# A change to a kernel

A Trainium2 kernel in raw Bass. Each change is traced through the code before it is run; then its result is given, and at the end why.

## The inputs

From the reference program:

~~~python
kernel_name = 'mk_adaln_attn_ffn_d2_seqx_r8_f1a274'
~~~

The reference program's inputs, by name, type and shape:

~~~text
x: float32 [4, 256, 256]
fside_BxSxS_0: float32 [4, 256, 256]
cond_512: float32 [4, 64]
L0_cond_w: float32 [256]
L0_cond_u: float32 [256]
L0_attn_Wq: float32 [256, 256]
L0_attn_Wk: float32 [256, 256]
L0_attn_Wv: float32 [256, 256]
L0_attn_Wo: float32 [256, 256]
L0_cond2_w: float32 [256]
L0_cond2_u: float32 [256]
L0_ffn_w1: float32 [1024, 256]
L0_ffn_g1: float32 [256]
L0_ffn_w2: float32 [1024, 256]
L0_ffn_g2: float32 [256]
L0_ffn_w3: float32 [256, 1024]
L0_ffn_g3: float32 [1024]
L1_cond_w: float32 [256]
L1_cond_u: float32 [256]
L1_attn_in_proj_w: float32 [1344, 256]
L1_attn_conv_w: float32 [768, 4]
L1_attn_conv_b: float32 [768]
L1_attn_dt_bias: float32 [64]
L1_attn_A_log: float32 [64]
L1_attn_D: float32 [64]
L1_attn_norm_w: float32 [512]
L1_attn_out_proj_w: float32 [256, 512]
L1_cond2_w: float32 [256]
L1_cond2_u: float32 [256]
L1_ffn_w_gate: float32 [8, 256]
L1_ffn_w1: float32 [8, 704, 256]
L1_ffn_w2: float32 [8, 256, 704]
L1_ffn_w3: float32 [8, 704, 256]
~~~

## The kernel

This version passes the check below. Parts that the changes do not touch are left out, as marked.

~~~python
import concourse.bass as bass
from concourse import mybir
from contextlib import ExitStack
from math import exp
P = 128
B, T, D = 4, 256, 256
N = B * T
CT = D // P
NT = N // P
HALF = 512
NCH = N // HALF
NH, HD = 16, 16
VW = 2 * HD
G4 = NH // 4
H = 1024
# ... lines 16 to 30 left out
E30 = exp(30.0)
MAGIC = 1.5 * 2.0 ** 23
def build(nc, a, arow, ypair, out):
# ... lines 34 to 40 left out
    with ExitStack() as ctx:
        def sb(name, shape, dt=F):
            return ctx.enter_context(nc.sbuf_tensor(name, shape, dt))
        def sem(name):
            return ctx.enter_context(nc.semaphore(name))
# ... lines 46 to 48 left out
        K = 1024
# ... lines 50 to 54 left out
        R = sb("R", [P, 4, NCH, CT * HALF])
# ... lines 56 to 67 left out
        wu = sb("wu", [P, 4, 2, CT])
# ... lines 69 to 83 left out
        cb = sb("cb", [P, B])
        ew = sb("ewx", [P, 4, CT])
        dec, omd, dq, rdq = (sb(n, [P, 4, CT, B]) for n in ("dec", "omd", "dq", "rdq"))
# ... lines 87 to 94 left out
        magic, half, mhalf = (sb(n, [P, 1]) for n in ("magic", "half", "mhalf"))
        ss3, msq3, root3, rms3, peak3, den3, oscale3, iscale3 = \
            (sb(n, [P, NT]) for n in ("ss3", "msq3", "root3", "rms3", "peak3", "den3", "oscale3", "iscale3"))
        def halves(o):
            return arena[:, o * K:(o + 2) * K].rearrange("p (a n) -> p a n", a=CT)
        fT, fc, ek, ekv = halves(0), halves(2), halves(4), halves(6)
        sums = [arena[:, w:w + K] for w in range(8 * K, 12 * K, K)]
        ekq, ekvq = arena[:, 12 * K:13 * K], sb("ekvq", [P, N])
# ... lines 103 to 108 stand in the diff
        zT = [arena[:, 17 * K + 512 * i:17 * K + 512 * (i + 1)] for i in range(2)]
        vv = arena[:, 18 * K:22 * K].rearrange("p (i h d) -> p i h d", i=NT, h=NH)
        pr = [arena[:, (22 + i) * K:(23 + i) * K].rearrange("p (j s) -> p j s", j=4) for i in range(2)]
# ... lines 112 to 118 left out
        gb = arena[:, 0:H]
        diagg = arena[:, K:K + 2 * CT * P].rearrange("p (a l n) -> p a l n", a=CT, l=2)
        FO = K + 2 * CT * P
        def ffn(k, words=K):
            return arena[:, FO + k:FO + k + words]
        def two(o, n):
            return [ffn(o + n * i, n) for i in range(2)]
        sqf = [ffn(c * K).rearrange("p (a n) -> p a n", a=CT) for c in range(2)]
        yq = [ffn((2 + l) * K).rearrange("p (a n) -> p a n", a=CT) for l in range(2)]
        xqT = [ffn((4 + l) * K).bitcast(BF).rearrange("p (a n) -> p a n", a=CT) for l in range(2)]
        hh, sw = two(6 * K, K), two(8 * K, 512)
        sq3 = ffn(9 * K)
        z3 = [ffn((10 + i) * K) for i in range(4)]
# ... lines 132 to 135 left out
        sg = R[:, 0:2].rearrange("p m c n -> p (m c n)").rearrange("p (i n) -> p i n", i=NT)
# ... lines 137 to 194 left out
        top = dmats[1][:, 512:512 + NT * NE].rearrange("p (i e) -> p i e", i=NT)
        tix = sb("tix", [P, NT, NE], U32)
        tixf = dmats[1][:, 576:576 + NT * NE].rearrange("p (i e) -> p i e", i=NT)
        oh = dmats[1][:, 384:384 + 2 * NT * NE].rearrange("p (s i e) -> p s i e", s=2, i=NT)
        mb = sb("mb", [P, NT, NE], BF)
        pick = dmats[1][:, 256:256 + 2 * NT * NE].rearrange("p (s i e) -> p s i e", s=2, i=NT)
# ... lines 201 to 206 left out
        here = dmats[0][:, 0:2 * NT * BLK].rearrange("p (s i b) -> p s i b", s=2, i=NT)
# ... lines 208 to 210 left out
        ble = dmats[1][:, 0:BLK * NE].rearrange("p (b e) -> p b e", b=BLK)
# ... lines 212 to 216 left out
        gid = sb("gid", [P, BLK], U32)
        PS = ctx.enter_context(nc.psum_tensor("PS", [P, 8, HALF], F))
# ... lines 219 to 225 stand in the diff
        ld_y = [sem(f"ld_y{i}") for i in range(4)]
        st_row = sem("st_row")
        st_y = sem("st_y")
        st_out = sem("st_out")
        NAMES = """dve_self act_self pool_self pe_cond act_cond dve_fmin act_euk dve_fc dve_den act_guess dve_R dve_scan
            act_wabs act_ek pe_wsum dve_winv act_tanh dve_tern act_exw act_atanh dve_ln act_sg dve_A pe_q pe_k pe_v
            act_q dve_k dve_v pe_sc dve_max act_exp pe_pt act_pt pe_z dve_zn pe_wo dve_x pe_at act_atok dve_xq pe_h
            act_sw dve_h act_ss3 pool_z3 dve_scale3 act_y3 dve_hq pe_hqt pe_o act_o pe_ot pe_gate act_gate pe_xbc
# ... lines 234 to 242 stand in the diff
            def done(ins, name=own):
                count[name] = count.get(name, 0) + 1
                ins.then_inc(S[name], 1)
                eng.wait_ge(S[name], count[name])
# ... lines 247 to 251 left out
        def _(sp):
            def load(dst, src, group):
                sp.dma_start(dst, src).then_inc(ld[group], 16)
            load(fT, a["fT"], "f")
            load(wu[:], a["wu"], "small")
            load(condT[:], a["condT"], "small")
            load(ones[:], a["ones"], "small")
            load(notfirst[:], a["notfirst"], "small")
            load(xT[:], a["xT"], "x")
            for w, n in enumerate(("w1T", "w2T", "w3T")):
                load(R[:, 1 + w].rearrange("p c n -> p (c n)"), a[n], "ffn")
            for n, m in (("ident", ident), ("negmask", negmaskf), ("ugt", ugt), ("tri", tri),
                         ("step", step), ("iota", iota)):
                load(m[:], a[n], "const")
            load(wqkv, a["wqkv"], "attn")
            load(wo, a["wo"], "attn")
            load(hmask[:], a["hmask"], "attn")
            for n, m in (("inproj", inproj), ("outproj", outproj), ("convw", convw), ("convb", convb), ("dtb", dtb),
                         ("alog", alog), ("dskip", dskip), ("normw", normw), ("wgate", wgate), ("gtf", gtf), ("lef", lef),
                         ("cmask", cmask)):
# ... lines 272 to 281 stand in the diff
                    .then_inc(st_row, 16)
            sp.wait_ge(S["pe_op"], NT)
            sp.wait_ge(S["dve_tab"], 1)
            for b in range(BLK):
                r = b % RING
                if b >= RING:
                    sp.wait_ge(S["pe_y"], b - RING + 1)
                if b == 1:
                    sp.wait_ge(ld_xin[0], 16)
                e = sp.value_load(tab[0:1, b:b + 1], min_val=0, max_val=NE - 1)
                we = a["moe"][bass.ds(e, 1), :, :].rearrange("e p n -> (e p) n")
                sp.dma_start(ring[:, r, 0:CT * UPW], we[:, 0:CT * UPW]).then_inc(ld_ring[r], 16)
                sp.dma_start(ring[:, r, CT * UPW:EW], we[:, CT * UPW:EW]).then_inc(ld_dn[r], 16)
            sp.wait_ge(st_y, 16 * BLK)
            for q in range(4):
                sp.dma_start(y01[:, 0, 2 * q:2 * q + 2, :], rows_of(0, q)).then_inc(ld_y[q], 16)
            for i in range(0, NT, 2):
                sp.wait_ge(S["dve_out"], i // 2 + 1)
                sp.dma_start(out[P * i:P * (i + 2), :].rearrange("(i p) n -> p i n", p=P), xtok[:, i:i + 2, :])\
                    .then_inc(st_out, 16)
            sp.wait_ge(st_out, 16 * NT // 2)
        @block.gpsimd
        def _(pool):
            done = chained(pool, "pool_self")
            pool.memset(vv[:, :, :, HD:VW], 0.0).then_inc(S["pool_pad"], 1)
            done(pool.memset(half[:], 0.5))
            done(pool.memset(mhalf[:], -0.5))
            pool.wait_ge(ld["gb"], 32)
            pool.wait_ge(ld["const"], 6 * 16)
            for ct in range(CT):
                for l in range(2):
                    last = pool.tensor_scalar(diagg[:, ct, l, :], ident[:], gcol[:, ct, l:l + 1], None, ALU.mult)
            last.then_inc(S["pool_diag"], 1)
            def roots(c):
                t = slice(4 * c, 4 * c + 4)
                pool.wait_ge(S["dve_msq"], c + 1)
                pool.tensor_tensor(root[:, t], msq[:, t], half[:].broadcast_to([P, 4]), ALU.pow).then_inc(S["pool_root"], 1)
                done(pool.tensor_tensor(rms1[:, t], msq[:, t], mhalf[:].broadcast_to([P, 4]), ALU.pow))
            def out_scales(c):
                t, four = slice(4 * c, 4 * c + 4), [P, 4, 2]
                pool.wait_ge(S["dve_den"], 8 + c + 1)
                done(pool.tensor_tensor(oscale[:, t, :], den[:, t, :], rms1[:, t].unsqueeze(2).broadcast_to(four), ALU.mult))
                pool.tensor_tensor(oscale[:, t, :], oscale[:, t, :], wat[:, 0:2].unsqueeze(1).broadcast_to(four), ALU.mult)\
                    .then_inc(S["pool_osc"], 1)
            def weighted(i):
                pool.wait_ge(S["dve_h"], 2 * i + 2)
                if i >= 4:
                    pool.wait_ge(S["act_y3"], i - 3)
                pool.tensor_tensor(z3[i % 4], hh[i % 2], gb, ALU.mult).then_inc(S["pool_z3"], 1)
            def roots3(p):
# ... lines 332 to 344 stand in the diff
            out_scales(1)
            for i in range(NT):
# ... lines 347 to 353 left out
            def steps(i):
                if i >= 2:
                    pool.wait_ge(S["pe_seg"], 4 * (i - 1))
                pool.tensor_tensor(stp[i % 2], dA[:, i, :].unsqueeze(2).broadcast_to([P, SH, Q]),
                                   step[:].unsqueeze(1).broadcast_to([P, SH, Q]), ALU.mult).then_inc(S["pool_stp"], 1)
            def masked_decay(i, half):
                pool.wait_ge(S["act_seg"], 4 * i + 2 * half + 2)
                pool.wait_ge(S["dve_tok"], i + 1)
                part = lm[i % 2][:, 32 * half:32 * half + 32, :]
                pool.tensor_tensor(part, part, gm[i % 2].unsqueeze(1).broadcast_to([P, 32, Q]), ALU.mult).then_inc(S["pool_m"], 1)
# ... lines 364 to 370 stand in the diff
            steps(1)
            masked_decay(0, 0)
# ... lines 373 to 394 left out
        def _(act):
# ... lines 396 to 402 left out
            act.wait_ge(ld["small"], 64)
            done(sc.activation(ew[:], wu[:, :, 0, :], ACT.Exp))
            sc.activation(ew[:], ew[:], ACT.Exp, scale=-1.0).then_inc(S["act_exw"], 1)
            def decay(i):
                m, c = divmod(i, 2)
                act.wait_ge(S["dve_dec"], 1)
                if i >= 2:
                    act.wait_ge(S["dve_scan"], 2 * (i - 1))
                for n in range(4):
                    ct, b = divmod(n, 2)
                    sc.activation(dmats[i % 2][:, n * T:(n + 1) * T], notfirst[:], ACT.Copy,
                                  scale=dec[:, m, ct, 2 * c + b:2 * c + b + 1]).then_inc(S["act_decay"], 1)
# ... lines 415 to 421 stand in the diff
                if i:
                    act.wait_ge(S["dve_scan"], 2 * i - 1 + w)
                for n in range(4):
                    ct, b = divmod(n, 2)
                    sc.activation(dst[:, n * T:(n + 1) * T], src[:, c, n * T:(n + 1) * T], ACT.Copy,
                                  scale=dq[:, m, ct, 2 * c + b:2 * c + b + 1]).then_inc(S[name], 1)
            for ct in range(CT):
                act.wait_ge(S["dve_fmin"], ct + 1)
                sc.activation(ek[:, ct, :], ek[:, ct, :], ACT.Exp).then_inc(S["act_ek"], 1)
                if ct == 0:
                    scaled_inputs(0, 0)
                decay(ct)
                if ct == 0:
                    scaled_inputs(0, 1)
            def bonus(i):
                m, c = divmod(i, 2)
                if i:
                    act.wait_ge(S["dve_num"], i)
                for ct in range(CT):
                    cols = slice(ct * HALF, (ct + 1) * HALF)
                    sc.activation(sums[0][:, cols], fT[:, c, cols], ACT.Exp, bias=wu[:, m, 1, ct:ct + 1])\
                        .then_inc(S["act_euk"], 1)
            def reciprocal_guess(i):
                db, df = sums[3], sums[2]
                act.wait_ge(S["dve_den"], i + 1)
                done(sc.activation(db, df, ACT.Relu, bias=tiny[:, 0:1]))
                done(sc.activation(db, db, ACT.Ln, bias=tiny[:, 1:2]))
                sc.activation(db, db, ACT.Exp, scale=-1.0).then_inc(S["act_guess"], 1)
            bonus(0)
            scaled_inputs(1, 0)
            reciprocal_guess(0)
            act.wait_ge(ld["ffn"], 48)
# ... lines 454 to 456 left out
            def sigmoid_x(m, c):
                act.wait_ge(ld["x"], 16)
# ... lines 459 to 465 left out
            for w in range(3):
                wv = R[:, 1 + w].rearrange("p c n -> p (c n)")
                sc.activation(wv, wv, ACT.Tanh, scale=winv[:, w:w + 1]).then_inc(S["act_tanh"], 1)
            sc.preload_act_table_set(LN_EXP)
            act.wait_ge(S["dve_ln"], 1)
            sc.activation(wat[:], wtmp[:], ACT.Ln).then_inc(S["act_atanh"], 1)
            bonus(1)
            scaled_inputs(1, 1)
            act.wait_ge(ld["attn"], 48)
            def queries(c):
                for mt in range(CT):
                    act.wait_ge(S["pe_q"], CT * c + mt + 1)
                    for e in range(2):
                        sc.activation(qT[e][:, c, mt, :], bank(mt), ACT.Copy, scale=hmask[:, e:e + 1]).then_inc(S["act_q"], 1)
            def pt_copy(u):
# ... lines 481 to 485 left out
                sc.activation(pt[u // 16][u % 2][:, 0:n], PSB[:, 4 * HALF:4 * HALF + n], ACT.Copy).then_inc(S["act_pt"], 1)
            def turned_sums(p):
                act.wait_ge(S["pe_r"], p + 1)
                sc.activation(rT[:, p % 2, :], PS[:, 6 + p % 2, 256:512], ACT.Copy).then_inc(S["act_rT"], 1)
            def weigh(u):
# ... lines 491 to 495 left out
                for j in range(4):
                    sc.activation(pr[u % 2][:, j, 0:n], PS[:, 2 * (u % 2) + j // 2, (j % 2) * 256:(j % 2) * 256 + n],
                                  ACT.Exp, bias=nmx[:, u % 2, j:j + 1],
# ... lines 499 to 514 stand in the diff
                    u = 16 * c + w
                    weigh(u)
                    if w:
# ... lines 518 to 524 stand in the diff
                pt_copy(16 * c + 15)
                if c:
                    sigmoid_x(1, 0)
# ... lines 528 to 533 left out
            for c in range(2):
                act.wait_ge(S["dve_A"], 3 + c)
                sc.activation(sqf[c], A[:, :, c * HALF:(c + 1) * HALF], ACT.Square).then_inc(S["act_sq"], 1)
            def silu(i):
                act.wait_ge(S["pool_osc"], i // 4 + 1)
                for k in (2 * i, 2 * i + 1):
# ... lines 540 to 542 left out
                    sc.activation(sw[k % 2], bank(2 * (k % 2)), ACT.Silu, scale=oscale[:, i, 0:1]).then_inc(S["act_sw"], 1)
# ... lines 544 to 546 left out
            def scaled(i):
                act.wait_ge(S["dve_scale3"], i // 2 + 1)
                if i >= 2:
                    act.wait_ge(S["dve_hq"], i - 1)
                sc.activation(y3[i % 2], z3[i % 4], ACT.Identity, scale=iscale3[:, i:i + 1], bias=magic[:])\
# ... lines 552 to 558 stand in the diff
                    .then_inc(S["act_o"], 1)
            for s in range(NT + 6):
                if s < NT:
# ... lines 562 to 573 left out
            act.wait_ge(ld["ssd"], 12 * 16)
            sc.preload_act_table_set(LN_EXP)
            done(sc.activation(anegb[:], alog[:], ACT.Exp), "act_exw")
            for k in range(XT):
                sc.activation(outproj[:, k, :], outproj[:, k, :], ACT.Copy, scale=normw[:, k:k + 1]).then_inc(S["act_opw"], 1)
# ... lines 579 to 581 left out
            done(sc.activation(soft, soft, ACT.Exp, scale=-1.0))
            sc.activation(soft, soft, ACT.Ln, bias=1.0).then_inc(S["act_sp2"], 1)
            def conv_start(n):
                act.wait_ge(S["pe_xbc"], 2 * n + 2)
                k, b = XBC_ORDER[n], XBC_BANK[n]
                done(sc.activation(xc[:, k, :], PSB[:, b * HALF:(b + 2) * HALF], ACT.Identity,
                                   scale=convw[:, k, 3:4], bias=convb[:, k:k + 1]), "act_cv")
            def decay_exp(n):
# ... lines 590 to 598 left out
                sc.activation(dst, src, ACT.Exp).then_inc(S["act_w"], 1)
# ... lines 600 to 617 left out
            def decays(i, q):
# ... lines 619 to 621 left out
                sc.activation(lm[i % 2][:, 16 * q:16 * q + 16, :].rearrange("p h t -> p (h t)"), bank(q % 2), ACT.Exp)\
                    .then_inc(S["act_seg"], 1)
            def state(i, c):
# ... lines 625 to 627 left out
                sc.activation(sst[:, c - 1, :], bank(4 + (c - 1) % 2), ACT.Copy).then_inc(S["act_s"], 1)
            def by_chunk(i):
# ... lines 630 to 632 left out
                for c in range(NC):
                    last = sc.activation(xbd[i % 2][:, :, c, :], xdt[i % 2].rearrange("p (h q) -> p h q", h=SH), ACT.Copy,
                                         scale=cmask[:, c:c + 1])
                last.then_inc(S["act_xbd"], 1)
            def turned(i):
# ... lines 638 to 641 left out
                sc.activation(hgT[i % 2].rearrange("p (l c t) -> p l c t", l=XT, c=NC), src, ACT.Copy)
                sc.activation(sqT[i % 2].rearrange("p (l c t) -> p l c t", l=XT, c=NC), src, ACT.Square).then_inc(S["act_hgt"], 1)
            def inverse_root(i):
                act.wait_ge(S["pe_op"], i + 1)
                if i >= 2:
# ... lines 647 to 655 stand in the diff
                    decays(i + 1, 0)
                    decays(i + 1, 1)
                state(i, 2)
                state(i, 3)
                if i + 1 < NT:
                    decays(i + 1, 2)
# ... lines 662 to 668 stand in the diff
                    inverse_root(i - 1)
                if i == NT - 2:
# ... lines 671 to 675 left out
            def token_rows(c):
                act.wait_ge(S["pe_at"], c + 5)
                sc.activation(rows[:, 4 * c:4 * c + 4, :], PSB[:, (4 + 2 * c) * HALF:(6 + 2 * c) * HALF].rearrange("p (i n) -> p i n", i=4),
                              ACT.Copy).then_inc(S["act_atok"], 1)
            def token_x(c):
                act.wait_ge(S["pe_xtok"], c + 1)
                sc.activation(xtok[:, 4 * c:4 * c + 4, :], PSB[:, (4 + 2 * c) * HALF:(6 + 2 * c) * HALF].rearrange("p (i n) -> p i n", i=4),
                              ACT.Copy).then_inc(S["act_xtok"], 1)
# ... lines 684 to 690 left out
            sc.activation(wt[:, 1, :], delta[:], ACT.Sigmoid, scale=-1.0).then_inc(S["act_xtok"], 1)
            sc.preload_act_table(ACT.Silu)
            def turned_block(b):
# ... lines 694 to 696 left out
                sc.activation(xbT[b % 2].rearrange("p k n -> p (k n)"), bank(6, 256), ACT.Copy).then_inc(S["act_xbt"], 1)
# ... lines 698 to 704 left out
            def result(b):
# ... lines 706 to 708 left out
                sc.activation(yb[b % YB], bank(7, 256), ACT.Copy).then_inc(S["act_y"], 1)
# ... lines 710 to 720 left out
            for i in range(NT):
                if i % 2 == 0:
                    act.wait_ge(ld_y[i // 2], 32)
                sc.activation(yw[:, i, :], y01[:, 1, i, :], ACT.Copy, scale=wt[:, 1, i:i + 1]).then_inc(S["act_yw"], 1)
        @block.vector
        def _(dve):
            done = chained(dve, "dve_self")
            v = nc.vector
            dve.wait_ge(ld["f"], 16)
            for ct in range(CT):
                done(v.tensor_scalar(ek[:, ct, :], fT[:, ct, :], 30.0, None, ALU.min), "dve_fmin")
            dve.wait_ge(S["act_exw"], 1)
            dve.wait_ge(S["act_cond"], 1)
            done(v.tensor_scalar(hf[:], tf[:], 0.5, 0.5, ALU.mult, ALU.add))
            done(v.tensor_scalar(cb[:], tf[:], 0.2, 0.8, ALU.mult, ALU.add))
            done(v.tensor_tensor(dec[:], ew[:].unsqueeze(3).broadcast_to([P, 4, CT, B]),
# ... lines 737 to 743 stand in the diff
            dve.wait_ge(ld["small"], 64)
            def tiles(w):
                return w.rearrange("p (a b t) -> p a b t", a=CT, b=B // NCH)
            def inputs(c):
                bs = slice(c * B // NCH, (c + 1) * B // NCH)
                done(v.tensor_tensor(tiles(fc[:, c, :]), tiles(fT[:, c, :]),
                                     cb[:, bs].unsqueeze(1).unsqueeze(3).broadcast_to([P, CT, B // NCH, T]), ALU.mult))
                dve.wait_ge(S["act_ek"], c + 1)
                done(v.tensor_tensor(ekv[:, c, :], ek[:, c, :], fc[:, c, :], ALU.mult), "dve_fc")
# ... lines 753 to 764 stand in the diff
                                              ALU.mult, ALU.add), "dve_scan")
                if k == 0:
                    dve.wait_ge(S["act_euk"], CT * (i + 1))
                    done(v.scalar_tensor_tensor(df, g, E30, df, ALU.min, ALU.add), "dve_den")
                if k == 3:
                    done(v.scalar_tensor_tensor(g, g, E30, fc[:, c, :], ALU.min, ALU.mult))
                    done(v.tensor_tensor(nf, nf, g, ALU.add), "dve_num")
                if k == 5:
                    dve.wait_ge(S["act_guess"], i + 1)
                    done(v.scalar_tensor_tensor(df, df, 1e-8, db, ALU.max, ALU.mult))
                    done(v.scalar_tensor_tensor(df, df, 2.0, db, ALU.subtract, ALU.mult))
                if k == 6:
                    done(v.scalar_tensor_tensor(R[:, m, c, :], nf, -1.0, df, ALU.mult, ALU.mult), "dve_R")
            def gate(m, c):
                dve.wait_ge(S["act_sg"], 2 * m + c + 1)
                a_ = A[:, :, c * HALF:(c + 1) * HALF]
                done(v.tensor_tensor(a_, a_, R[:, m, c, :].rearrange("p (a n) -> p a n", a=CT), ALU.mult), "dve_A")
            def ternary_scales():
                dve.wait_ge(S["pe_wsum"], 1)
                done(v.tensor_scalar(wsc[:], bank(6, 3), 1.0 / (D * H), None, ALU.mult))
                done(v.tensor_scalar(winv[:], wsc[:], 1e-8, None, ALU.add))
                done(v.reciprocal(winv[:], winv[:]), "dve_winv")
                done(v.tensor_scalar(wtmp[:], wsc[:], -1.0, 1.0, ALU.mult, ALU.add))
                done(v.reciprocal(wtmp[:], wtmp[:]))
                done(v.tensor_scalar(wsc[:], wsc[:], 1.0, None, ALU.add))
# ... lines 790 to 794 left out
            def values(c):
                for i in range(4 * c, 4 * c + 4):
                    dve.wait_ge(S["pe_v"], i + 1)
# ... lines 798 to 805 stand in the diff
            gate(0, 0)
# ... lines 807 to 812 stand in the diff
                                     ALU.add, ALU.subtract), "dve_tern")
            dve.wait_ge(ld["const"], 6 * 16)
# ... lines 815 to 820 left out
            def add_attention(i):
                dve.wait_ge(S["pe_wo"], i + 1)
                sl = xT[:, :, i * P:(i + 1) * P]
                done(v.tensor_tensor(sl, sl, PS[:, 7, 0:256].rearrange("p (a n) -> p a n", a=CT), ALU.add), "dve_x")
            def inverse_sums(p):
                dve.wait_ge(S["act_exp"], 8 * (p + 1))
                done(v.reciprocal(rinv[:, p % 2, :], esum[:, p % 2, :]), "dve_rinv")
            def normalise(p):
                dve.wait_ge(S["act_rT"], p + 1)
                o = 256 * (p % 2)
                done(v.tensor_tensor(zT[p // 2 % 2][:, o:o + 256], PS[:, 6 + p % 2, 0:256], rT[:, p % 2, :], ALU.mult), "dve_zn")
            def maxima(u):
# ... lines 833 to 835 left out
                    dve.wait_ge(S["act_exp"], 4 * (u - 1))
                src = PSB[:, 2 * (u % 2) * HALF:(2 * (u % 2) + 2) * HALF].rearrange("p (j s) -> p j s", j=4)
# ... lines 838 to 849 stand in the diff
                    if w % 2 and w >= 3:
                        inverse_sums(u // 2 - 1)
                    maxima(u)
                    if w % 2 == 0 and w >= 4:
                        normalise(u // 2 - 2)
                    if u in (1, 2, 3):
# ... lines 856 to 862 stand in the diff
                if c == 0:
                    gate_part(16)
# ... lines 865 to 875 left out
            def add_x(psum, mt, ch, name):
                sl = xT[:, mt, ch * HALF:(ch + 1) * HALF]
                done(v.tensor_tensor(sl, sl, psum, ALU.add), name)
            dve.wait_ge(S["act_atanh"], 1)
            done(v.tensor_scalar(wat[:], wat[:], 0.5 / 127.0, None, ALU.mult))
            dve.wait_ge(ld["gb"], 32)
# ... lines 882 to 885 left out
            def peaks(p):
                dve.wait_ge(S["pe_at"], p + 1)
                b = PEAK_BANK[p]
                done(v.tensor_reduce(peak[:, 2 * p:2 * p + 2, :], PS[:, b:b + 2, :].rearrange("p i (l n) -> p i l n", l=2), X,
                                     ALU.max, apply_absolute_value=True), "dve_peak")
            def mean_squares(c):
                dve.wait_ge(S["pe_ss"], c + 1)
                done(v.tensor_scalar(msq[:, 4 * c:4 * c + 4], PS[:, 4 + 3 * c, 0:4], 1.0 / D, 1e-8, ALU.mult, ALU.add), "dve_msq")
            def denominators(c):
                t = slice(4 * c, 4 * c + 4)
                dve.wait_ge(S["pool_root"], c + 1)
# ... lines 897 to 899 left out
            def quantised(c):
                cols = slice(c * HALF, (c + 1) * HALF)
                dve.wait_ge(S["pe_rows"], c + 1)
                for l in range(2):
                    for ct in range(CT):
                        done(v.scalar_tensor_tensor(yq[l][:, ct, :], A[:, ct, cols], g127[:, ct, l:l + 1],
                                                    bank(ROWS_BANK[c] + l), ALU.mult, ALU.mult))
                    done(v.tensor_scalar(xqT[l][:, :, cols], yq[l], MAGIC, MAGIC, ALU.add, ALU.subtract), "dve_xq")
# ... lines 908 to 917 left out
            def add_tok(i):
                dve.wait_ge(S["pe_ot"], i + 1)
                sl = xT[:, :, i * P:(i + 1) * P]
                done(v.tensor_tensor(sl, sl, PS[:, 7, 0:256].rearrange("p (a n) -> p a n", a=2), ALU.add), "dve_x")
            def products(i):
# ... lines 923 to 925 left out
                for k in (2 * i, 2 * i + 1):
                    dve.wait_ge(S["act_sw"], k + 1)
                    done(v.scalar_tensor_tensor(hh[i % 2][:, (k % 2) * HALF:(k % 2 + 1) * HALF], bank(2 * (k % 2) + 1),
                                                oscale[:, i, 1:2], sw[k % 2], ALU.mult, ALU.mult), "dve_h")
            def peaks3(i):
                dve.wait_ge(S["pool_z3"], i + 1)
# ... lines 932 to 938 stand in the diff
            def whole(i):
                dve.wait_ge(S["act_y3"], i + 1)
                if i >= 2:
                    dve.wait_ge(S["pe_hqt"], i - 1)
                done(v.tensor_scalar(hq[i % 2], y3[i % 2], MAGIC, None, ALU.subtract), "dve_hq")
            def turned_hidden(i):
# ... lines 945 to 947 left out
                done(v.tensor_copy(hqT[i % 2], PS[:, 5 + i % 2, :].bitcast(BF).rearrange("p (k n) -> p k n", k=HT)), "dve_hqt")
            dve.wait_ge(S["pool_osc"], 2)
# ... lines 950 to 965 left out
            dve.wait_ge(ld["ssd"], 12 * 16)
# ... lines 967 to 1007 left out
            def gated(i):
# ... lines 1009 to 1014 left out
                done(v.tensor_tensor(u[:, :, 1:, :], yo[:, :, 1:, :],
                                     es[:, 1:, i, :].rearrange("p c h -> p h c").unsqueeze(3).broadcast_to(later), ALU.mult))
                if i % 2 == 0:
                    done(v.tensor_tensor(u[:, :, 1:, :], u[:, :, 1:, :], yd[:, :, 1:, :], ALU.add))
                    done(v.tensor_tensor(h4[:, :, 0, :], yd[:, :, 0, :], g[:, :, 0, :], ALU.mult))
                    done(v.tensor_tensor(h4[:, :, 1:, :], u[:, :, 1:, :], g[:, :, 1:, :], ALU.mult), "dve_hg")
                else:
                    full = [P, 16, NC, SP_]
                    done(v.tensor_tensor(vv4, chunked(bank(5)),
                                         est[:, :, i // 2, :].rearrange("p c h -> p h c").unsqueeze(3).broadcast_to(full), ALU.mult))
                    done(v.tensor_tensor(vt, vt, bank(6), ALU.add))
                    done(v.tensor_tensor(vv4[:, :, 1:, :], vv4[:, :, 1:, :], u[:, :, 1:, :], ALU.add))
                    done(v.tensor_tensor(h4, vv4, g, ALU.mult), "dve_hg")
            def add_out(i):
                dve.wait_ge(S["act_rs"], i + 1)
                t2 = t1.rearrange("p (a n) -> p a n", a=CT)
                done(v.tensor_tensor(t2, PS[:, 3, 256:512].rearrange("p (a n) -> p a n", a=CT),
# ... lines 1032 to 1047 stand in the diff
            b48 = [P, 4, NE]
            def top_values(c):
                h = slice(4 * c, 4 * c + 4)
# ... lines 1051 to 1054 left out
            def top_two(c):
                h = slice(4 * c, 4 * c + 4)
# ... lines 1057 to 1059 left out
                for s in range(2):
                    done(v.tensor_tensor(oh[:, s, h, :], iota[:].unsqueeze(1).broadcast_to(b48),
                                         tixf[:, h, s:s + 1].broadcast_to(b48), ALU.is_equal))
                done(v.tensor_tensor(delta[:, h], top[:, h, 0], top[:, h, 1], ALU.subtract))
                done(v.tensor_tensor(mb[:, h, :], oh[:, 0, h, :], oh[:, 1, h, :], ALU.add), "dve_mask")
            def places(c):
                h = slice(4 * c, 4 * c + 4)
                dve.wait_ge(ld["route"], 5 * 16)
# ... lines 1068 to 1070 left out
                done(v.tensor_reduce(rnk[:, :, h], pick[:, :, h, :], X, ALU.add))
                done(v.tensor_scalar(quo[:, :, h], rnk[:, :, h], 1.0 / P, -63.5 / P, ALU.mult, ALU.add))
                done(v.tensor_scalar(quo[:, :, h], quo[:, :, h], MAGIC, MAGIC, ALU.add, ALU.subtract))
                done(v.scalar_tensor_tensor(pos[:, :, h], quo[:, :, h], -float(P), rnk[:, :, h], ALU.mult, ALU.add))
                four = [P, 4, P]
                for s in range(2):
                    done(v.tensor_tensor(posoh[:, s, h, :], iop[:].unsqueeze(1).broadcast_to(four),
                                         pos[:, s, h].unsqueeze(2).broadcast_to(four), ALU.is_equal))
# ... lines 1079 to 1131 left out
            for q in range(4):
# ... lines 1133 to 1135 left out
                dve.wait_ge(S["act_yw"], 2 * q + 2)
# ... lines 1137 to 1139 left out
        def _(pe):
# ... lines 1141 to 1147 left out
            pe.wait_ge(ld["small"], 64)
# ... lines 1149 to 1151 left out
            pe.wait_ge(ld["attn"], 48)
            pe.wait_ge(ld["const"], 6 * 16)
# ... lines 1154 to 1168 left out
            def scores(u):
# ... lines 1170 to 1174 left out
                ct, ch, t = g // 2, i // 4, (i % 4) * P
# ... lines 1176 to 1194 left out
            def values(u):
# ... lines 1196 to 1209 left out
                if u % 2:
                    pe.wait_ge(S["dve_rinv"], p + 1)
# ... lines 1212 to 1215 left out
                    last.then_inc(S["pe_r"], 1)
# ... lines 1217 to 1222 left out
            pe.wait_ge(S["pool_pad"], 1)
# ... lines 1224 to 1239 left out
            def turn_in(p):
                pe.wait_ge(S["pool_diag"], 1)
                pe.wait_ge(S["dve_A"], 3 + p // 2)
                if p == 3:
                    pe.wait_ge(S["dve_peak"], 1)
# ... lines 1245 to 1249 left out
            def square_sums(c):
                pe.wait_ge(S["act_sq"], c + 1)
                for i in range(4):
                    last = acc(PS[:, 4 + 3 * c, i:i + 1], [(sqf[c][:, ct, i * P:(i + 1) * P], ones[:, 0:1]) for ct in range(CT)])
                last.then_inc(S["pe_ss"], 1)
            def scale_rows(c):
                pe.wait_ge(S["dve_iden"], c + 1)
                pe.wait_ge(S["dve_peak"], c + 2)
# ... lines 1258 to 1261 left out
                last.then_inc(S["pe_rows"], 1)
# ... lines 1263 to 1272 left out
            def turn_hidden(i):
                pe.wait_ge(S["dve_hq"], i + 1)
                if i >= 2:
                    pe.wait_ge(S["dve_hqt"], i - 1)
# ... lines 1277 to 1280 left out
            def down(i):
                pe.wait_ge(S["dve_hqt"], i + 1)
# ... lines 1283 to 1293 left out
            def steps_in(ch):
                pe.wait_ge(ld["ssd"], 12 * 16)
# ... lines 1296 to 1374 left out
            def tokens(i):
# ... lines 1376 to 1378 left out
                if i >= 3:
                    pe.wait_ge(S["act_hgt"], i - 2)
                    pe.wait_ge(S["dve_x"], X_FFN + i - 2)
                tok = slice(i * P, (i + 1) * P)
# ... lines 1383 to 1410 left out
                acc(bank(4 + (c - 1) % 2), [(btok[i % 2][0:m, :], xw[i % 2][0:m, c - 1, :])], "pe_s")
            def within(i):
# ... lines 1413 to 1419 stand in the diff
                        mm(o[column(l), :, c, :], xc[:, l, chunk_of(i, c)], diag[:, l, :], start=(c == 0), stop=False)
                pe.wait_ge(S["act_xbd"], i + 1)
# ... lines 1422 to 1445 left out
            def output(i):
                pe.wait_ge(S["act_hgt"], i + 1)
# ... lines 1448 to 1566 left out
                if b:
                    down_block(b - 1)
            down_block(BLK - 1)
# ... lines 1570 to 1576 stand in the diff
X_FFN = X_ATT + NT
X_SSD = X_FFN + NT
def arrange(x):
# ... lines 1580 to 1583 left out
    def pv(v):
        return np.ascontiguousarray(v.reshape(-1, P).T)
    def rows(v):
        return np.ascontiguousarray(np.broadcast_to(v, (P,) + v.shape))
    o = {}
    o["xT"] = kt(x["x"].reshape(N, D).T)
    o["fT"] = kt(x["fside_BxSxS_0"].reshape(N, D).T).reshape(P, CT, NCH, HALF).transpose(0, 2, 1, 3).reshape(P, NCH, -1)
    o["condT"] = np.ascontiguousarray(x["cond_512"].T)
    mods = ("L0_cond", "L0_cond2", "L1_cond", "L1_cond2")
    o["wu"] = np.ascontiguousarray(np.stack([np.stack([pv(x[m + "_w"]), pv(x[m + "_u"])], 1) for m in mods], 1))
    o["wqkv"] = np.stack([kt(x["L0_attn_" + n].T) for n in ("Wq", "Wk", "Wv")], 1)
    wo = np.zeros((4, 4, VW, D), f4)
    wo[:, :, 0:HD] = x["L0_attn_Wo"].T.reshape(4, 4, HD, D)
    o["wo"] = wo.reshape(4, P, D).transpose(1, 0, 2)
    o["w1T"] = kt(x["L0_ffn_w1"].T).reshape(P, -1)
    o["w2T"] = kt(x["L0_ffn_w2"].T).reshape(P, -1)
    o["w3T"] = kt(x["L0_ffn_w3"].T).reshape(P, -1)
    o["gb"] = rows(x["L0_ffn_g3"])
    o["gcol"] = np.stack([pv(x["L0_ffn_g1"]), pv(x["L0_ffn_g2"])], 2)
    w = x["L1_attn_in_proj_w"]
    o["inproj"] = kt(w.T)
    o["outproj"] = kt(x["L1_attn_out_proj_w"].T)
# ... lines 1606 to 1658 left out
~~~

## The check

Each version is built for the chip and then run in the instruction-level simulator with its race detector on. The run must end, and the outputs must be finite and agree with the reference within bounds. A version can fail by a data race, a semaphore race, a deadlock, NaN or inf, wrong values, a read of memory that it has not written, or a refusal by the build. The simulator fills memory that was never written with NaN and refuses most reads of bytes that still belong to an earlier tile.

## Change 1, to the kernel above

~~~diff
--- before.py
+++ after.py
@@ -103,6 +103,14 @@
         tiny = sb("tiny", [P, 2])
         dmats = [sb(f"dmat{i}", [P, N]) for i in range(2)]
         wter = arena[:, 27 * K:30 * K].bitcast(BF).rearrange("p (w n) -> p w n", w=3)
+        uf = [ekvq[:, 512 + T * i:512 + T * (i + 1)] for i in range(2)]
+        uek, ufc, uxe, uxv = [dmats[0][:, T * i:T * (i + 1)] for i in range(4)]
+        ug, unf, udf, udb = [dmats[1][:, T * i:T * (i + 1)] for i in range(4)]
+        def unit(t):
+            c, ct, b = t // 4, t // 2 % 2, t % 2
+            n = 2 * c + b
+            cols = slice(ct * HALF + b * T, ct * HALF + (b + 1) * T)
+            return c, ct, n, cols
         def by_half(o):
             return arena[:, o * K:(o + 2) * K].rearrange("p (c a n) -> p c a n", c=NCH, a=CT)
         qT, kT = [by_half(13), R[:, 0].rearrange("p c (a n) -> p c a n", a=CT)], by_half(15)
@@ -219,7 +227,7 @@
         PSB = PS[:, :, :].rearrange("p b n -> p (b n)")
         def bank(i, n=HALF):
             return PS[:, i, 0:n]
-        ld = {k: sem("ld_" + k) for k in ("x", "f", "const", "small", "ffn", "attn", "ssd", "gb", "route")}
+        ld = {k: sem("ld_" + k) for k in ("x", "f", "const", "small", "ffn", "attn", "ssd", "gb", "route", "unit")}
         ld_ring = [sem(f"ld_ring{i}") for i in range(RING)]
         ld_xin = [sem(f"ld_xin{i}") for i in range(RING)]
         ld_dn = [sem(f"ld_dn{i}") for i in range(RING)]
@@ -234,9 +242,9 @@
             act_cv dve_cv act_xc pe_dt dve_dtx act_sp2 dve_dt pe_tok dve_tok pool_stp pe_seg act_seg pool_m pe_yd
             pe_yo dve_hg act_opw pe_op pe_lg dve_mask pe_rank dve_tab pe_xtok act_xtok pe_xbt act_xbt act_si dve_hb
             pe_y act_y dve_tokv pe_ids dve_gid dve_out pe_up pe_w act_w dve_xdt dve_xw pe_s act_s act_xbd pe_t
-            act_hgt act_rs dve_dec act_decay pool_pad dve_rinv pe_r act_rT dve_num act_ekq act_ekvq act_sq act_yw
-            dve_dq dve_hqt dve_iden dve_msq dve_peak pe_rows pe_ss pool_diag pool_osc pool_osc3 pool_root pool_root3
-            pool_skip""".split()
+            act_hgt act_rs dve_dec act_decay pool_pad dve_rinv pe_r act_rT dve_num act_ekq act_ekvq act_sq act_uguess
+            act_uin act_yw dve_hqt dve_iden dve_msq dve_peak dve_uden dve_umin dve_unum pe_rows pe_ss pool_diag
+            pool_osc pool_root""".split()
         S = {n: sem(n) for n in NAMES}
         def chained(eng, own):
             count = {}
@@ -272,10 +280,16 @@
                 load(m[:], a[n], "ssd")
             for n, m in (("biota", biota), ("iop", iop), ("pcol", pcol), ("padrow", padrow), ("tcol", tcol)):
                 load(m[:], a[n], "route")
-            sp.wait_ge(S["dve_R"], 8)
-            sp.wait_ge(S["act_euk"], 16)
+            sp.wait_ge(S["dve_R"], 6)
+            sp.wait_ge(S["act_euk"], 12)
             load(gb, a["gb"], "gb")
             load(gcol[:], a["gcol"], "gb")
+            sp.wait_ge(S["dve_num"], 6)
+            for t in range(8):
+                c, ct, n, cols = unit(t)
+                if t >= 2:
+                    sp.wait_ge(S["act_uin"], 3 * (t - 1))
+                load(uf[t % 2], a["fT"][:, c, cols], "unit")
             for c in range(2):
                 sp.wait_ge(S["act_atok"], c + 1)
                 sp.dma_start(arow[512 * c:512 * (c + 1), :].rearrange("(i p) n -> p i n", p=P), rows[:, 4 * c:4 * c + 4, :])\
@@ -332,13 +346,13 @@
                 t = slice(2 * p, 2 * p + 2)
                 pool.wait_ge(S["act_ss3"], 2 * p + 2)
                 done(pool.tensor_scalar(msq3[:, t], ss3[:, t], 1.0 / H, 1e-8, ALU.mult, ALU.add))
-                pool.tensor_tensor(root3[:, t], msq3[:, t], half[:].broadcast_to([P, 2]), ALU.pow).then_inc(S["pool_root3"], 1)
+                pool.tensor_tensor(root3[:, t], msq3[:, t], half[:].broadcast_to([P, 2]), ALU.pow).then_inc(S["pool_root"], 1)
                 done(pool.tensor_tensor(rms3[:, t], msq3[:, t], mhalf[:].broadcast_to([P, 2]), ALU.pow))
                 done(pool.tensor_scalar(rms3[:, t], rms3[:, t], wat[:, 2:3], None, ALU.mult))
             def out_scales3(p):
                 t = slice(2 * p, 2 * p + 2)
                 pool.wait_ge(S["dve_scale3"], p + 1)
-                pool.tensor_tensor(oscale3[:, t], den3[:, t], rms3[:, t], ALU.mult).then_inc(S["pool_osc3"], 1)
+                pool.tensor_tensor(oscale3[:, t], den3[:, t], rms3[:, t], ALU.mult).then_inc(S["pool_osc"], 1)
             roots(0)
             roots(1)
             out_scales(0)
@@ -364,7 +378,7 @@
             pool.wait_ge(ld["ssd"], 12 * 16)
             for k in range(XT):
                 last = pool.tensor_scalar(diag[:, k, :], ident[:], dskip[:, k:k + 1], None, ALU.mult)
-            last.then_inc(S["pool_skip"], 1)
+            last.then_inc(S["pool_diag"], 1)
             pool.wait_ge(S["dve_dt"], 1)
             steps(0)
             pool.wait_ge(S["pe_gate"], NT)
@@ -415,7 +429,7 @@
             def scaled_inputs(i, w):
                 m, c = divmod(i, 2)
                 src, dst, name = ((ek, ekq, "act_ekq"), (ekv, ekvq, "act_ekvq"))[w]
-                act.wait_ge(S["dve_dq"], 1)
+                act.wait_ge(S["dve_dec"], 2)
                 act.wait_ge(S["act_ek"], c + 1)
                 if w:
                     act.wait_ge(S["dve_fc"], min(c, i) + 1)
@@ -499,16 +513,17 @@
                                   accum_out=esum[:, u // 2 % 2, 4 * (u % 2) + j:4 * (u % 2) + j + 1]).then_inc(S["act_exp"], 1)
             def gate_part(n):
                 i, k = 1 + n // FRAME, n % FRAME
-                if k == 0 and i < 7:
-                    scaled_inputs(i + 1, 0)
-                if k == 4 and i < 7:
-                    scaled_inputs(i + 1, 1)
                 if k == 1:
                     reciprocal_guess(i)
-                if k == 2 and i < 7:
-                    decay(i + 1)
-                if k == 3 and i < 7:
-                    bonus(i + 1)
+                if i < GATES - 1:
+                    if k == 2:
+                        decay(i + 1)
+                    if k == 3:
+                        scaled_inputs(i + 1, 0)
+                    if k == 4:
+                        bonus(i + 1)
+                    if k == 5:
+                        scaled_inputs(i + 1, 1)
             for c in range(2):
                 queries(c)
                 for w in range(16):
@@ -518,7 +533,7 @@
                         pt_copy(u - 1)
                     if w % 2 and w >= 3:
                         turned_sums(u // 2 - 1)
-                    if u + 4 * c < 7 * FRAME:
+                    if u + 4 * c < (GATES - 1) * FRAME:
                         gate_part(u + 4 * c)
                 if c:
                     sc.preload_act_table(ACT.Sigmoid)
@@ -552,7 +567,7 @@
                     .then_inc(S["act_y3"], 1)
             def out_rows(i):
                 act.wait_ge(S["pe_o"], i + 1)
-                act.wait_ge(S["pool_osc3"], i // 2 + 1)
+                act.wait_ge(S["pool_osc"], i // 2 + 3)
                 if i >= 2:
                     act.wait_ge(S["pe_ot"], i - 1)
                 sc.activation(otok[i % 2], bank(4, D), ACT.Copy, scale=oscale3[:, i:i + 1])\
@@ -647,9 +662,24 @@
                     act.wait_ge(S["dve_x"], X_FFN + i - 1)
                 done(sc.activation(rsb[i % 2], bank(3, P), ACT.Ln, scale=1.0 / DIN, bias=eps5[:]))
                 sc.activation(rsb[i % 2], rsb[i % 2], ACT.Exp, scale=-0.5).then_inc(S["act_rs"], 1)
+            def unit_inputs(t):
+                c, ct, n, cols = unit(t)
+                act.wait_ge(S["dve_umin"], t + 1)
+                if t:
+                    act.wait_ge(S["dve_unum"], t)
+                done(sc.activation(uek, uek, ACT.Exp))
+                sc.activation(uxe, uek, ACT.Copy, scale=dq[:, 3, ct, n:n + 1]).then_inc(S["act_uin"], 1)
+                sc.activation(ufc, uf[t % 2], ACT.Copy, scale=cb[:, n:n + 1]).then_inc(S["act_uin"], 1)
+                sc.activation(ug, uf[t % 2], ACT.Exp, bias=wu[:, 3, 1, ct:ct + 1]).then_inc(S["act_uin"], 1)
+            def unit_guess(t):
+                act.wait_ge(S["dve_uden"], t + 1)
+                done(sc.activation(udb, udf, ACT.Relu, bias=tiny[:, 0:1]))
+                done(sc.activation(udb, udb, ACT.Ln, bias=tiny[:, 1:2]))
+                sc.activation(udb, udb, ACT.Exp, scale=-1.0).then_inc(S["act_uguess"], 1)
             for q in range(4):
                 decays(0, q)
             by_chunk(0)
+            unit_inputs(0)
             for i in range(NT):
                 state(i, 1)
                 if i + 1 < NT:
@@ -662,7 +692,9 @@
                     decays(i + 1, 3)
                 if i % 2 == 0:
                     state(i, 4)
+                unit_guess(i)
                 if i + 1 < NT:
+                    unit_inputs(i + 1)
                     by_chunk(i + 1)
                 if i:
                     turned(i - 1)
@@ -737,7 +769,7 @@
                                  hf[:].unsqueeze(1).unsqueeze(1).broadcast_to([P, 4, CT, B]), ALU.mult), "dve_dec")
             done(v.tensor_scalar(omd[:], dec[:], -1.0, 1.0, ALU.mult, ALU.add))
             done(v.scalar_tensor_tensor(dq[:], dec[:], 1.0, omd[:], ALU.add, ALU.mult))
-            done(v.tensor_scalar(dq[:], dq[:], 1e-12, None, ALU.max), "dve_dq")
+            done(v.tensor_scalar(dq[:], dq[:], 1e-12, None, ALU.max), "dve_dec")
             done(v.reciprocal(rdq[:], dq[:]))
             done(v.memset(tiny[:, 0:1], -1e-8))
             done(v.memset(tiny[:, 1:2], 1e-8))
@@ -753,12 +785,13 @@
             def gate_step(i, k):
                 m, c = divmod(i, 2)
                 g, nf, df, db = sums
-                x, y, name = (ekq, df, "act_ekq") if k == 1 else (ekvq[:], nf, "act_ekvq")
                 dmat = dmats[i % 2]
+                x, y, name = (ekq, df, "act_ekq") if k in (1, 7) else (ekvq[:], nf, "act_ekvq")
                 if k in (1, 2):
                     dve.wait_ge(S["act_decay"], 4 * (i + 1))
                     dve.wait_ge(S[name], 4 * (i + 1))
                     done(v.tensor_tensor_scan(y, dmat[:, 0:N], x, 0.0, ALU.mult, ALU.add))
+                if k in (7, 8):
                     ends = y.rearrange("p (a b t) -> p a b t", a=CT, b=2)[:, :, :, T - 1]
                     done(v.tensor_tensor(ends, ends, rdq[:, m, :, 2 * c:2 * c + 2], ALU.mult))
                     done(v.tensor_tensor_scan(y[:, 0:N - 1][:, ::-1], dmat[:, 1:N][:, ::-1], y[:, 0:N - 1][:, ::-1], y[:, N - 1:N],
@@ -798,8 +831,10 @@
                     done(v.tensor_copy(vv[:, i, :, 0:HD], bank(4 + i % 4, D).rearrange("p (h d) -> p h d", h=NH)), "dve_v")
             inputs(0)
             gate_step(0, 1)
+            gate_step(0, 7)
             gate_step(0, 0)
             gate_step(0, 2)
+            gate_step(0, 8)
             gate_step(0, 3)
             gate_step(0, 5)
             gate_step(0, 6)
@@ -807,6 +842,7 @@
             ternary_scales()
             inputs(1)
             gate_step(1, 1)
+            gate_step(1, 7)
             def ternary(w):
                 dve.wait_ge(S["act_tanh"], w + 1)
                 done(v.tensor_scalar(wter[:, w, :], R[:, 1 + w].rearrange("p c n -> p (c n)"), MAGIC, MAGIC,
@@ -838,12 +874,12 @@
                 done(v.tensor_reduce(nmx[:, u % 2, :], src[:, :, 0:P * (tt + 1)], X, ALU.max, negate=True), "dve_max")
             def gate_part(n):
                 i, k = 1 + n // FRAME, n % FRAME
-                for part in ((0,), (2,), (3,), (5, 6), ())[k]:
+                for part in ((0,), (2,), (8,), (3,), (5, 6), (), ())[k]:
                     gate_step(i, part)
-                if n == 3:
+                if n == 4:
                     gate(0, 1)
-                if k == 4 and i < 7:
-                    gate_step(i + 1, 1)
+                if k >= 5 and i < GATES - 1:
+                    gate_step(i + 1, 1 if k == 5 else 7)
             for c in range(2):
                 for w in range(16):
                     u = 16 * c + w
@@ -856,7 +892,7 @@
                         ternary(u - 1)
                     if w % 4 == 0 and w >= 8:
                         add_attention(u // 4 - 2)
-                    if u + 4 * c < 7 * FRAME:
+                    if u + 4 * c < (GATES - 1) * FRAME:
                         gate_part(u + 4 * c)
                 inverse_sums(8 * c + 7)
                 normalise(8 * c + 6)
@@ -932,7 +968,7 @@
                 done(v.tensor_reduce(peak3[:, i:i + 1], z3[i % 4], X, ALU.max, apply_absolute_value=True))
             def scales3(p):
                 t = slice(2 * p, 2 * p + 2)
-                dve.wait_ge(S["pool_root3"], p + 1)
+                dve.wait_ge(S["pool_root"], p + 3)
                 done(v.scalar_tensor_tensor(den3[:, t], root3[:, t], 1e-4, peak3[:, t], ALU.mult, ALU.max))
                 done(v.reciprocal(iscale3[:, t], den3[:, t]))
                 done(v.tensor_scalar(iscale3[:, t], iscale3[:, t], 127.0, None, ALU.mult), "dve_scale3")
@@ -1032,16 +1068,47 @@
                                      rsb[i % 2].unsqueeze(1).broadcast_to([P, CT, P]), ALU.mult))
                 sl = xT[:, :, i * P:(i + 1) * P]
                 done(v.tensor_tensor(sl, sl, t2, ALU.add), "dve_x")
+            def unit_min(t):
+                dve.wait_ge(ld["unit"], 16 * (t + 1))
+                if t:
+                    dve.wait_ge(S["act_uin"], 3 * t)
+                done(v.tensor_scalar(uek, uf[t % 2], 30.0, None, ALU.min), "dve_umin")
+            def unit_scan(t, x, y):
+                c, ct, n, cols = unit(t)
+                d = dec[:, 3, ct, n:n + 1].broadcast_to([P, T])
+                done(v.tensor_tensor_scan(y, d, x, 0.0, ALU.mult, ALU.add))
+                done(v.tensor_tensor(y[:, T - 1:T], y[:, T - 1:T], rdq[:, 3, ct, n:n + 1], ALU.mult))
+                done(v.tensor_tensor_scan(y[:, 0:T - 1][:, ::-1], d[:, 1:T], y[:, 0:T - 1][:, ::-1], y[:, T - 1:T], ALU.mult, ALU.add))
+            def unit_den(t):
+                dve.wait_ge(S["act_uin"], 3 * (t + 1))
+                unit_scan(t, uxe, udf)
+                done(v.scalar_tensor_tensor(udf, ug, E30, udf, ALU.min, ALU.add), "dve_uden")
+            def unit_num(t):
+                done(v.tensor_tensor(uxv, uxe, ufc, ALU.mult))
+                unit_scan(t, uxv, unf)
+                done(v.scalar_tensor_tensor(ug, ug, E30, ufc, ALU.min, ALU.mult))
+                done(v.tensor_tensor(unf, unf, ug, ALU.add), "dve_unum")
+            def unit_out(t):
+                c, ct, n, cols = unit(t)
+                dve.wait_ge(S["act_uguess"], t + 1)
+                done(v.scalar_tensor_tensor(udf, udf, 1e-8, udb, ALU.max, ALU.mult))
+                done(v.scalar_tensor_tensor(udf, udf, 2.0, udb, ALU.subtract, ALU.mult))
+                done(v.scalar_tensor_tensor(R[:, 3, c, cols], unf, -1.0, udf, ALU.mult, ALU.mult))
+            unit_min(0)
             dve.wait_ge(S["act_xc"], 6)
             front(0)
             dve.wait_ge(S["act_gate"], NT)
             for i in range(NT):
                 if i:
                     gated(i - 1)
+                unit_den(i)
                 if i >= 2:
                     add_out(i - 2)
+                unit_num(i)
                 if i + 1 < NT:
+                    unit_min(i + 1)
                     front(i + 1)
+                unit_out(i)
             gate(3, 0)
             gated(NT - 1)
             add_out(NT - 2)
@@ -1413,7 +1480,7 @@
                 if i:
                     pe.wait_ge(S["dve_hg"], i)
                 else:
-                    pe.wait_ge(S["pool_skip"], 1)
+                    pe.wait_ge(S["pool_diag"], 2)
                 o = bank(6).rearrange("p (h c q) -> p h c q", h=16, c=NC)
                 for c in range(NC):
                     for l in range(XT):
@@ -1570,7 +1637,8 @@
 XBC_BANK = (2, 4, 6, 2, 4, 6)
 XBC_ORDER = (4, 5, 0, 1, 2, 3)
 SBEF = (0, 4, 7, 11, 14, 18, 21, 25)
-FRAME = 5
+FRAME = 7
+GATES = 6
 PEAK_BANK = (0, 2, 5, 0)
 ROWS_BANK = (2, 5)
 X_ATT = NT
~~~

### Trace

Step 1. The hunks, in order.
- Views: `uf` over `ekvq[:, 512:1024]`; `uek, ufc, uxe, uxv` over `dmats[0]`; `ug, unf, udf, udb` over `dmats[1]`; helper `unit(t)`.
- `ld` gains "unit". NAMES drops `pool_osc3`, `pool_root3`, `pool_skip`, `dve_dq` and gains `act_uguess`, `act_uin`, `dve_uden`, `dve_umin`, `dve_unum`.
- SP: `dve_R` wait 6, `act_euk` wait 12, then `dve_num` 6 and eight loads into `uf[t % 2]`.
- Pool: `roots3` increments `pool_root`, `out_scales3` increments `pool_osc`, the skip diagonal increments `pool_diag`.
- ACT: `scaled_inputs` waits `dve_dec` 2; `gate_part` is re-timed; `out_rows` waits `pool_osc` at i//2+3; `unit_inputs` and `unit_guess` join the SSD loop.
- DVE: `dve_dec` is incremented twice; gate steps 1 and 2 split off reverse steps 7 and 8; `gate_part` is re-timed; `scales3` waits `pool_root` at p+3; unit functions are added.
- PE: waits `pool_diag` 2. Constants: FRAME 7, GATES 6.

Step 2. Merged semaphores. `roots(0)` and `roots(1)` take `pool_root` to 1 and 2, and `roots3(p)` takes it to p+3, which is what `scales3` waits for. `pool_osc` runs 1, 2, then p+3; `out_rows(0)` waits 3 and `out_rows(7)` waits 6. `pool_diag` is 1 after `diagg` and 2 after `diag`; PE waits 1 in `turn_in` and 2 in `within(0)`. Each has one incrementing engine. `dve_dec` goes to 1 at `dec` and 2 at the final `dq`, with a wait inside `done` after each. The total rises by two semaphores. Nothing suggests 256 is near.

Step 3. Do the frames deadlock? ACT and DVE both run n = 0..15 and 20..34 in the printed loops. The calls for 16..19 are partly in hidden lines, but 5*7 equals the old 7*5, so the range is unchanged.
- n=0 (i=1): DVE step 0 waits `act_euk` 4, given by `bonus(1)`, and makes `dve_den` 2.
- n=1: DVE step 2 waits `act_ekvq` 8, given before the loop. ACT `reciprocal_guess(1)` waits `dve_den` 2.
- n=2: DVE step 8 makes `dve_scan` 4. ACT `decay(2)` waits `dve_scan` 2.
- n=3: DVE step 3 makes `dve_num` 2. ACT `scaled_inputs(2, 0)` waits `dve_scan` 3.
- n=4: DVE steps 5 and 6 wait `act_guess` 2. ACT `bonus(2)` waits `dve_num` 2.
- n=5: DVE `gate_step(2, 1)` waits `act_decay` 12 and `act_ekq` 12, both issued. ACT `scaled_inputs(2, 1)` waits `dve_scan` 4.
- n=6: DVE does step 7.
The frames advance. The last gate, i=5, ends at n=32, and the i < 5 guards stop any seventh.

Step 4. Do the split scans leave a hazard? Step 7 increments `dve_scan` after the reverse scan of `df`. `ekq` was last read by the forward scan before it, so `scaled_inputs(i, 0)` at 2i-1 is safe. `decay(i+1)` reuses the `dmats` buffer of gate i-1 at `dve_scan` 2i, after that gate's step 8. `df` is rewritten by `gate_step(i+1, 1)` only after step 6 of gate i. `gate(0, 1)` at n=4 follows step 6 of gate 1 in the same call. Closed.

Step 5. SP. Six gates give `dve_R` 6 and 6*2 = 12 for `act_euk`. `gb` overwrites `fT[:, 0]`, whose late reader is `bonus`; all twelve increments cover it. The wait for `dve_num` 6 follows step 3 of gate 5, after every scan that reads `ekvq`. Source shape: `o["fT"]` is (P, 2, 1024) with ct*512 + token inside; `cols` for t=3 (c=0, ct=1, b=1) is 768:1024 and n=1. The indices fit.

Step 6. Which increments can meet `dve.wait_ge(ld["unit"], 16 * (t + 1))`? The loop issues
`load(uf[t % 2], a["fT"][:, c, cols], "unit")` with `then_inc(ld[group], 16)`. For t=0 and t=1 no wait stands between the two DMAs, since the guard is `if t >= 2`. Both are in flight on `ld["unit"]`. `unit_min(0)` waits for 16. The Trainium skill's DMA page says that a DMA's 16 is made of separate increments from up to 16 engines finishing independently, that DMAs on one queue do not complete in order, and that two in-flight DMAs sharing a semaphore can meet such a wait before the first has landed.
Eight increments of load 0 and eight of load 1 also make 16.

Step 7. Does a later guard restore order? Load 2 waits `act_uin` 3, which needs `unit_inputs(0)`, which needs `dve_umin` 1, which needs the wait of 16 itself. That orders load 2 after the wait of 16 but not load 1. At t=1, `unit_min(1)` waits 32, while load 2 needs only `act_uin` 3, so load 2 may be in flight beside load 1. For t=3, load 4 starts at `act_uin` 9, while `unit_min(3)` waits 64; again two share the semaphore. Only t=7 waits for the total, 128. No other wait separates the loads. The rest of the printed code either waits for a group's total (`ld["small"]` 64, `ld["const"]` 96, `ld["gb"]` 32) or gives each slot its own semaphore (`ld_ring[r]`, `ld_y[q]`). The new wait does neither. This is a wait that different increments can meet.

Step 8. Buffers in the unit pipeline. `uek` is rewritten by `unit_min(t)` after `act_uin` 3t. `uxe`, `ufc`, `ug` are rewritten after `dve_unum` t. `udb` at unit t follows `dve_uden` t+1, itself after `unit_out(t-1)` on DVE. `uf[t % 2]` is reloaded after `act_uin` 3(t-1), past both readers. These hold.

Step 9. Does the SSD loop hang? DVE issues `unit_min(i + 1)` before `front(i + 1)`, and ACT issues `unit_inputs(i + 1)` before `by_chunk(i + 1)`. `unit_out(i)` waits for `unit_guess(i)`, whose own wait needs only `unit_den(i)`. SP stays in the unit loop until `act_uin` 18, and its following stores need `act_atok`, later anyway. No cycle appears in printed lines. Whether hidden SSD views use `dmats` or the upper half of `ekvq` in this phase cannot be seen. The printed `top`, `oh`, `pick`, `ble` and `here` belong to routing, printed after the loop.

Step 10. Values: `unit_scan` multiplies the end by `rdq` and scans back with the constant `dec`, matching the gate arithmetic; `R[:, 3, c, cols]` is filled before `gate(3, 0)`. The one certain fault by the printed lines is the shared `ld["unit"]` count. It exists structurally on every schedule, even if both loads landed long before the wait. The forecast is a semaphore race at the first partial wait on `ld["unit"]`.

Verdict before the run: it fails with a semaphore race (chance of passing: 14 in 100).

### Result

The version deadlocked.

~~~text
DeadlockException: Deadlock detected!
simulate(): machine quiescent with 32 timeline(s) still parked — deadlock:
  core 0 I-1472: parked on SemWait { wait: SyncWait { sync_type: semaphore, id: 253, ant_name: Some("pool_osc"), wait_mode: sem_ge_imm, wait_value: Some(1), wait_reg: None }, receive_overhead_ns: 4 }
  core 0 I-2921: parked on SemWait { wait: SyncWait { sync_type: semaphore, id: 253, ant_name: Some("pool_osc"), wait_mode: sem_ge_imm, wait_value: Some(2), wait_reg: None }, receive_overhead_ns: 11 }
  core 0 I-5153: parked on SemWait { wait: SyncWait { sync_type: semaphore, id: 172, ant_name: Some("dve_h"), wait_mode: sem_ge_imm, wait_value: Some(1), wait_reg: None }, receive_overhead_ns: 29 }
  core 0 I-605: parked on SemWait { wait: SyncWait { sync_type: semaphore, id: 137, ant_name: Some("dve_den"), wait_mode: sem_ge_imm, wait_value: Some(9), wait_reg: None }, receive_overhead_ns: 35 }
[cut]
~~~

## Trying a fix

The cut message parks I-605 on `dve_den` at 9; the `pool_osc` waits at 1 and 2 and the `dve_h` wait at 1 are likely consequences. `out_scales(0)` waits for `8 + c + 1`, where 8 counted one `dve_den` per gate. `GATES = 6` leaves six from step 0; the two calls of the left-out `denominators` tail likely add one each, so the count ends at 8. Pool therefore never increments `pool_osc`. The wait needs the new gate count as its base. Step 6 also names a real fault: load 1 is ordered neither after the 16-wait nor after load 0. Each unit load must follow the preceding wait. `dve_umin` at t proves that, needs no further semaphore, and keeps one load ahead of its unit.

~~~diff
--- before.py
+++ after.py
@@ -290,4 +290,6 @@
                 if t >= 2:
                     sp.wait_ge(S["act_uin"], 3 * (t - 1))
+                if t:
+                    sp.wait_ge(S["dve_umin"], t)
                 load(uf[t % 2], a["fT"][:, c, cols], "unit")
             for c in range(2):
@@ -334,5 +336,5 @@
             def out_scales(c):
                 t, four = slice(4 * c, 4 * c + 4), [P, 4, 2]
-                pool.wait_ge(S["dve_den"], 8 + c + 1)
+                pool.wait_ge(S["dve_den"], GATES + c + 1)
                 done(pool.tensor_tensor(oscale[:, t, :], den[:, t, :], rms1[:, t].unsqueeze(2).broadcast_to(four), ALU.mult))
                 pool.tensor_tensor(oscale[:, t, :], oscale[:, t, :], wat[:, 0:2].unsqueeze(1).broadcast_to(four), ALU.mult)\
~~~

`out_scales` now waits for 7 and 8, which six gates and two denominator calls supply. Load t starts only after `unit_min(t - 1)` has passed its wait, so no two unit loads share the count in flight. Load 0 needs nothing from DVE's unit phase, so no cycle arises. The remaining risk is a left-out count based on eight gates, or a left-out SSD view over `dmats` or `ekvq`, which the early deadlock would have hidden. Chance of passing: 80 in 100.

The patched version passed the check.

The run confirms that the gates and `denominators` reach 7 and 8, the part the try inferred from left-out lines. The patch cures the deadlock. The `dve_umin` hunk follows from the code, but no run tested it alone, and the patched version was not run on a chip. The try's "must follow the preceding wait" is stricter than the rule: a semaphore for each half of `uf`, or a wait on SP for `ld["unit"]` at 16 * t before load t, would also keep another load's increments out of a partial count. The hunk gives up any two unit loads in flight together, and makes the `act_uin` guard redundant, since `unit_min(t - 1)` already waits for `act_uin` 3(t - 1).

## Why change 1 failed

The code decides this case: a wait for at least a count must not ask for more than all the increments of its semaphore can give. Before the change, eight gates put the same constant within reach. A chip would hang as well, because no instruction supplies the missing increment.

The second fault rests on the Trainium skill's DMA page: a DMA's 16 is a sum of separate completions, so a partial wait proves one load landed only if no other load's increments can fill its count.

The trace in hindsight. Step 2 went wrong. It wrote "`pool_osc` runs 1, 2, then p+3" without checking that Pool could reach those increments. `pool.wait_ge(S["dve_den"], 8 + c + 1)` is printed unchanged. Step 3 counted `dve_den` to 2 and established that gates stop at i=5, but never carried the total of 6 to that wait. Step 9 then found no cycle after looking only at the SSD loop. Step 10 wrongly called the semaphore race the one certain fault and forecast it as the result. Step 2 also said that nothing suggests 256 is near, but the message gives `pool_osc` the id 253, close to the 256 semaphores that the Trainium skill's overview gives a NeuronCore; that was not the fault here.

The race of steps 6 and 7 is real by the printed code, but the first run did not get as far as its wait: DVE's unit code comes after its own `dve.wait_ge(S["pool_osc"], 2)`, which could not be met. The patched version does not have it, since each load after the first is issued only once the wait for the load before it has passed.

To carry over. When a change removes or moves trips of a loop that increments a semaphore, recount every wait on that semaphore across all engines, including unchanged lines whose constant holds the old trip count.
